# A change to a kernel

A Trainium2 kernel in Tile for eight cores. Each change is traced through the code before it is run; then its result is given, and at the end why.

## The inputs

From the reference program:

~~~python
kernel_name = 'mk_seq_postln_d1_jaxref_r8_c81600'
~~~

The reference program's inputs, by name, type and shape, before any split over the cores:

~~~text
L0_attn_x: bfloat16 [32, 256, 128]
L0_attn_Wq: bfloat16 [512, 128]
L0_attn_Wk: bfloat16 [512, 128]
L0_attn_Wv: bfloat16 [1024, 128]
L0_ffn_w1_w: bfloat16 [512, 128]
L0_ffn_w1_s: bfloat16 [512]
L0_ffn_w2_w: bfloat16 [512, 128]
L0_ffn_w2_s: bfloat16 [512]
L0_ffn_h1_w: bfloat16 [512, 512]
L0_ffn_h1_s: bfloat16 [512]
L0_ffn_h2_w: bfloat16 [512, 512]
L0_ffn_h2_s: bfloat16 [512]
L0_ffn_w3_w: bfloat16 [128, 512]
L0_ffn_w3_s: bfloat16 [128]
~~~

## The kernel

This version passes the check below.

~~~python
from concourse import bass, mybir
from concourse.libnrt import (
    PhysicalAddress,
    get_dma_mask_from_physical,
    logical_to_physical_core_id,
)
from concourse.masks import make_identity
AF = mybir.ActivationFunctionType
ALU = mybir.AluOpType
BF = mybir.dt.bfloat16
F32 = mybir.dt.float32
ET = mybir.EngineType
B, H, EPS = 4, 8, 1e-5
GROUPS = ((0, 1, 2), (3, 4, 5), (6, 7))
BANK = 2048
WARM = 24
ORDER = """
QK_0_0_1/s/0 QK_0_1_1/s/1 QK_0_0_0/v/2 QK_0_1_0/s/3 V_1_0_0/v/4 V_0_1_0/s/5 S_1_1/-/6 QK_0_1_3/v/0 QK_1_0_0/s/1
QK_0_0_2/v/2 V_1_0_1/v/3 V_0_1_1/s/4 V_0_0_1/v/5 S_0_1/-/6 S_0_0/-/0 FH_1_0/-/ QK_0_0_3/v/2 QK_0_1_2/v/4 QK_1_1_1/s/3
V_0_0_0/v/5 V_1_1_1/v/2 S_0_3/-/6 FH_0_2/-/ S_0_2/-/0 V_2_0_0/s/4 FW_0/-/ V_2_0_1/v/3 V_1_1_0/v/5 QK_1_1_2/s/2
PP_0_2/-/6 V_2_1_0/s/3 PP_0_1/-/0 FH_0_1/-/ S_1_2/-/4 S_1_3/-/6 FW_1/-/ PS_0_1/-/ PP_0_0/-/2 QK_1_0_1/s/0 V_3_1_1/s/1
V_3_0_0/s/4 QK_1_0_2/v/5 PS_0_0/-/ PP_1_2/-/6 S_1_0/-/2 PS_0_2/-/ S_2_1/-/0 PS_0_3/-/ QK_1_1_0/v/5 V_3_0_1/v/4
V_2_1_1/v/6 V_3_1_0/s/7 PP_1_1/-/2 PS_1_1/-/ S_2_2/-/4 S_3_2/-/0 LNA_0/-/ PP_1_0/-/6 S_2_0/-/2 PP_2_1/-/4 S_3_1/-/0
LNB_0/-/ S_3_0/-/6 PP_2_0/-/2 PP_3_1/-/4 X1T_0/s/0 PS_1_0/-/ PP_3_0/-/6 PS_1_2/-/ PS_1_3/-/ PS_2_0/-/ LNA_1/-/
QK_1_1_3/s/1 L0_0_1/-/0,2 LNB_1/-/ FH_0_0/-/ FH_0_3/-/ QK_1_0_3/s/3 L0_0_0/-/4,5 HS_3_0/-/1 HS_3_1/-/ FH_1_3/-/
S_2_3/-/6 S_3_3/-/2 HS_2_0/-/0 PP_2_2/-/6 X1T_1/s/4 PP_3_2/-/2 L0_1_0/-/5,4 PS_2_1/-/ L0_1_1/-/6,7 FH_1_2/-/
H1_0_1/-/2 HS_2_1/-/ FH_1_1/-/ LNA_2/-/ FLAG/-/ HS_3_2/-/ LNA_3/-/ H1_0_0/-/3 H1_1_1/-/2 FLAGPE/-/5 FLAGV/-/
H1_1_0/-/3 LNB_2/-/ LNB_3/-/ X1T_2/v/2 IF/-/ H2_1_1/-/0 X1T_3/v/1 L0_2_0/-/4,5 L0_2_1/-/6,7 L0_3_0/-/3,2 L0_3_1/-/1,0
H2_1_0/-/4 FW3/-/ H2_0_0/-/5 L3_1/-/6 H2_0_1/-/4 H1_2_0/-/5 LNC_1/-/ L3_0/-/7 LNC_0/-/ H1_2_1/-/6 H1_3_0/-/7
H2_2_0/-/3 H2_2_1/-/2 H1_3_1/-/1 L3_2/-/0 LND_0/-/ CC/-/ H2J_0_1/-/4 H2J_0_0/-/1 LND_1/-/ H2J_1_0/-/5 GA_0/-/ LNC_2/-/
LND_2/-/ H2J_1_1/-/4 GA_1/-/ L3J_0/-/6 LNCJ_0/-/ L3J_1/-/7 LNCJ_1/-/ LNDJ_0/-/ LNDJ_1/-/ GA_2/-/ GA_3/-/
"""
HEADSUM = (4, 4, 1, 0)
def input_shard_spec():
    return {"L0_attn_x": (("core_a", "core_b", "hbm"), None, None)}
def kernel(tc, ins, outs):
    nc = tc.nc
    out = outs[0]
    x = ins["L0_attn_x"]
    with (
        tc.sbuf_pool(name="const", bufs=1) as cp,
        tc.sbuf_pool(name="work", bufs=2) as wp,
        tc.sbuf_pool(name="pt", bufs=6) as pp,
        tc.psum_pool(name="psum", bufs=1) as ps,
    ):
        uid = [0]
        def bank(b, shape, dt=F32):
            uid[0] += 1
            return ps.tile(shape, dt, name=f"ps{uid[0]}", tag=f"ps{uid[0]}", offset=b * BANK)
        xT = cp.tile([128, B, 256], BF, name="xT")
        xn = cp.tile([128, B, 2, 128], BF, name="xn")
        wqn = cp.tile([128, 4, 128], BF, name="wqn")
        wkn = cp.tile([128, 4, 128], BF, name="wkn")
        wqT = cp.tile([128, 512], BF, name="wqT")
        wkT = cp.tile([128, 512], BF, name="wkT")
        wvT = cp.tile([128, 8, 128], BF, name="wvT")
        wr = [cp.tile([128, 512], BF, name="w1r"), cp.tile([128, 512], BF, name="w2r")]
        hr = [cp.tile([128, 4, 512], BF, name="h1r"), cp.tile([128, 4, 512], BF, name="h2r")]
        w3r = cp.tile([128, 4, 128], BF, name="w3r")
        w1T = cp.tile([128, 512], BF, name="w1T")
        w2T = cp.tile([128, 512], BF, name="w2T")
        h1T = cp.tile([128, 4, 512], BF, name="h1T")
        h2T = cp.tile([128, 4, 512], BF, name="h2T")
        w3T = cp.tile([128, 4, 128], BF, name="w3T")
        srow = [cp.tile([128, n], BF, name=f"srow{i}") for i, n in enumerate((512, 512, 512, 512, 128))]
        def dmaT(o, i):
            nc.sync.dma_start(out=o, in_=i, transpose=True)
        def dma_srow(eng, i):
            sn = ins[f"L0_ffn_{('w1', 'w2', 'h1', 'h2', 'w3')[i]}_s"]
            eng.dma_start(out=srow[i][:], in_=sn.rearrange("(a o) -> a o", a=1).to_broadcast([128, sn.shape[0]]))
        zero = cp.tile([128, 128], BF, name="zero")
        nc.vector.memset(zero[:], 0.0)
        nc.sync.dma_start(out=wqn[:], in_=ins["L0_attn_Wq"].rearrange("(p c) d -> p c d", c=4))
        nc.scalar.dma_start(out=wkn[:], in_=ins["L0_attn_Wk"].rearrange("(p c) d -> p c d", c=4))
        warm = cp.tile([128, 1], F32, name="warm")
        nc.vector.memset(warm[:], 0.0)
        nc.scalar.activation(out=warm[:], in_=warm[:], func=AF.Exp)
        dmaT(xT[:, 0:2].rearrange("d b n -> d (b n)"), x[0:2].rearrange("b n d -> (b n) d"))
        dma_srow(nc.scalar, 2)
        dmaT(wvT[:].rearrange("i c d -> i (c d)"), ins["L0_attn_Wv"][:, :])
        dma_srow(nc.scalar, 3)
        dmaT(xT[:, 2:4].rearrange("d b n -> d (b n)"), x[2:4].rearrange("b n d -> (b n) d"))
        nc.scalar.dma_start(out=xn[:, 0:3], in_=x[0:3].rearrange("b (p j) d -> p b j d", p=128))
        dmaT(hr[0][:], ins["L0_ffn_h1_w"][:, :])
        dmaT(hr[1][:], ins["L0_ffn_h2_w"][:, :])
        dmaT(wr[0][:], ins["L0_ffn_w1_w"][:, :])
        dma_srow(nc.sync, 0)
        dmaT(wr[1][:], ins["L0_ffn_w2_w"][:, :])
        dma_srow(nc.sync, 1)
        dmaT(w3r[:], ins["L0_ffn_w3_w"][:, :])
        dma_srow(nc.sync, 4)
        for r in range(2):
            nc.sync.dma_start(out=xn[64 * r : 64 * r + 64, 3], in_=x[3].rearrange("(j q r) d -> r q j d", j=2, r=2)[r])
        ident = cp.tile([128, 128], BF, name="ident")
        make_identity(nc, ident[:])
        kc = cp.tile([128, 4, 2], F32, name="kc")
        nc.gpsimd.memset(kc[:, :, 0:1], EPS)
        nc.gpsimd.memset(kc[:, :, 1:2], -0.5)
        ones = cp.tile([128, 1], BF, name="ones")
        nc.gpsimd.memset(ones[:], 1.0)
        V = cp.tile([128, B, 2, 8, 129], BF, name="V")
        nc.gpsimd.memset(V[:, :, :, :, 128:129].rearrange("p b m h o -> p (b m h) o"), 1.0)
        g = nc.gpsimd
        def fold_w(i):
            g.tensor_tensor(out=(w1T, w2T)[i][:], in0=wr[i][:], in1=srow[i][:], op=ALU.mult)
        def fold_h(i, ic):
            g.tensor_tensor(out=(h1T, h2T)[i][:, ic, :], in0=hr[i][:, ic, :], in1=srow[2 + i][:], op=ALU.mult)
        def fold_w3():
            g.tensor_tensor(out=w3T[:], in0=w3r[:], in1=srow[4][:].unsqueeze(1).to_broadcast([128, 4, 128]), op=ALU.mult)
        def evac(o, i, eng):
            if eng == "v":
                nc.vector.tensor_copy(out=o, in_=i)
            else:
                nc.scalar.copy(out=o, in_=i)
        QT = cp.tile([128, 4, B, 256], BF, name="QT")
        KT = cp.tile([128, 4, B, 256], BF, name="KT")
        x1 = cp.tile([128, B, 2, 128], BF, name="x1")
        x1T = cp.tile([128, B, 2, 128], BF, name="x1T")
        recv = [cp.tile([128, 8, n, 2, 128], BF, name=f"recv{n}") for n in (2, 1)]
        yj = cp.tile([128, 2, 128], BF, name="yj")
        recv += [cp.tile([64, 7, 2, 128], BF, name=f"recvj{j}") for j in range(2)]
        R = cp.tile([128, B, 2, 8, 1], F32, name="R")
        def fl(t):
            return t.rearrange("p b j d -> p (b j) d")
        def fl2(t):
            return t.rearrange("p b j d -> p (b j d)")
        def xq(b):
            if b < 3:
                return xT[:, b, :].rearrange("d (p j) -> d j p", j=2)
            return xT[:, b, :].rearrange("d (j q r) -> d j r q", j=2, r=2)
        def xk(half):
            return xT[:, 2 * half : 2 * half + 2, :].rearrange("d b n -> d (b n)")
        def qk1(w, half, c, eng, bk):
            wT, dst = ((wqT, QT), (wkT, KT))[w]
            t = bank(bk, [128, 512])
            lhsT = wT[:, 128 * c : 128 * c + 128]
            if w == 1:
                nc.tensor.matmul(t[:], lhsT=lhsT, rhs=xk(half), start=True, stop=True)
            else:
                for i in range(2):
                    nc.tensor.matmul(t[:, 256 * i : 256 * i + 256], lhsT=lhsT, rhs=xq(2 * half + i), start=True, stop=True)
            evac(dst[:, c, 2 * half : 2 * half + 2].rearrange("p b n -> p (b n)"), t[:], eng)
        def v1(b, mb, k, eng, bk):
            t = bank(bk, [128, 4, 128])
            nc.tensor.matmul(t[:].rearrange("p c d -> p (c d)"), lhsT=xT[:, b, 128 * mb : 128 * mb + 128],
                             rhs=wvT[:, 4 * k : 4 * k + 4].rearrange("p c d -> p (c d)"), start=True, stop=True)
            evac(V[:, b, mb, 4 * k : 4 * k + 4, 0:128], t[:], eng)
        def ln_stats(srcs, eps_dve=False, sqrt_act=False):
            n = len(srcs)
            st = wp.tile([128, 4, 6], F32, tag="st", name="st", bufs=4)
            mv = wp.tile([128, 4, 2], F32, tag="mv", name="mv", bufs=4)
            rs = wp.tile([128, 4, 1], F32, tag="rs", name="rs", bufs=4)
            for j in range(n):
                nc.vector.bn_stats(out=st[:, j, :], in_=srcs[j])
            for j in range(n):
                nc.vector.bn_aggr(out=mv[:, j, :], in_=st[:, j, :])
            if sqrt_act:
                nc.scalar.activation(out=rs[:, 0:n], in_=mv[:, 0:n, 1:2], func=AF.Sqrt, bias=kc[:, 0, 0:1])
                nc.vector.reciprocal(out=rs[:, 0:n], in_=rs[:, 0:n])
                return mv, rs
            if eps_dve:
                nc.vector.tensor_scalar(out=rs[:, 0:n], in0=mv[:, 0:n, 1:2], scalar1=EPS, scalar2=None, op0=ALU.add)
            else:
                nc.gpsimd.tensor_tensor(out=rs[:, 0:n], in0=mv[:, 0:n, 1:2], in1=kc[:, 0:n, 0:1], op=ALU.add)
            nc.gpsimd.tensor_tensor(out=rs[:, 0:n], in0=rs[:, 0:n], in1=kc[:, 0:n, 1:2], op=ALU.pow)
            return mv, rs
        def ln_apply(srcs, dsts, mv, rs):
            for j in range(len(srcs)):
                nc.vector.tensor_scalar(out=dsts[j], in0=srcs[j], scalar1=mv[:, j, 0:1], scalar2=rs[:, j],
                                        op0=ALU.subtract, op1=ALU.mult)
        pts, zs, accs, lns = {}, {}, {}, {}
        def scores(b, c, bk):
            t = bank(bk, [128, 2, 2, 256])
            for mb in range(2):
                for hh in range(2):
                    sl = slice(64 * hh, 64 * hh + 64)
                    nc.tensor.matmul(t[:, hh, mb, :], lhsT=KT[sl, c, b, 128 * mb : 128 * mb + 128],
                                     rhs=QT[sl, c, b, :], start=True, stop=True)
            pt = pp.tile([128, 2, 2, 256], BF, tag="pt", name="pt")
            nc.scalar.activation(out=pt[:], in_=t[:], func=AF.Exp)
            pts[b, c] = pt
        def pv(b, gi, bk):
            g = GROUPS[gi]
            n = len(g)
            if b not in zs:
                zs[b] = wp.tile([128, 2, 8, 128], BF, tag="z", name="z", bufs=3)
            t = bank(bk, [128, 2, 512])
            for nb in range(2):
                for s, h in enumerate(g):
                    for mb in range(2):
                        nc.tensor.matmul(t[:, nb, 129 * s : 129 * s + 129],
                                         lhsT=pts[b, h // 2][:, h % 2, mb, 128 * nb : 128 * nb + 128],
                                         rhs=V[:, b, mb, h, :], start=(mb == 0), stop=(mb == 1))
            o = t[:, :, 0 : 129 * n].rearrange("p b (s d) -> p b s d", d=129)
            r = R[:, b, :, g[0] : g[0] + n]
            nc.vector.reciprocal(out=r, in_=o[:, :, :, 128:129])
            nc.vector.tensor_tensor(out=zs[b][:, :, g[0] : g[0] + n, :], in0=o[:, :, :, 0:128],
                                    in1=r.to_broadcast([128, 2, n, 128]), op=ALU.mult)
        zps = {}
        def poolsum(b, i):
            z, g = zs[b], nc.gpsimd
            if HEADSUM[b] == 1:
                if b not in zps:
                    zps[b] = wp.tile([128, 2, 4, 128], BF, tag="zp", name="zp")
                g.tensor_tensor(out=zps[b][:, :, 2 * i : 2 * i + 2], in0=z[:, :, 4 * i : 4 * i + 2], in1=z[:, :, 4 * i + 2 : 4 * i + 4], op=ALU.add)
                return
            if b not in zps:
                zps[b] = wp.tile([128, 2, 4, 128], F32, tag="zq", name="zq")
            q = zps[b]
            if i < 2:
                g.tensor_tensor(out=q[:, :, 2 * i : 2 * i + 2], in0=z[:, :, 4 * i : 4 * i + 2], in1=z[:, :, 4 * i + 2 : 4 * i + 4], op=ALU.add)
            elif i == 2:
                g.tensor_tensor(out=q[:, :, 0:2], in0=q[:, :, 0:2], in1=q[:, :, 2:4], op=ALU.add)
            else:
                a = wp.tile([128, 2, 128], F32, tag="acc", name="acc")
                g.tensor_tensor(out=a[:], in0=q[:, :, 0, :], in1=q[:, :, 1, :], op=ALU.add)
                g.tensor_tensor(out=a[:], in0=a[:], in1=xn[:, b], op=ALU.add)
                accs[b] = a
        def headsum(b, gi, bk=None):
            if gi == 0:
                accs[b] = bank(bk, [128, 2, 128])
                nc.tensor.matmul(accs[b][:], lhsT=ident[:], rhs=xn[:, b], start=True, stop=False)
            if HEADSUM[b] == 1:
                parts, end = [zps[b][:, :, k, :] for k in (2 * gi, 2 * gi + 1)], gi == 1
            else:
                parts, end = [zs[b][:, :, h, :] for h in GROUPS[gi]], gi == 2
            for k, z in enumerate(parts):
                nc.tensor.matmul(accs[b][:], lhsT=ident[:], rhs=z, start=False, stop=(end and k == len(parts) - 1))
        def acc(b):
            return [accs[b][:, j, :] for j in range(2)]
        def ln1_a(b):
            lns[b] = ln_stats(acc(b))
        def ln1_b(b):
            ln_apply(acc(b), [x1[:, b, j, :] for j in range(2)], *lns[b])
        g0 = [wp.tile([128, 4, 512], BF, tag="g0", name=f"g0{i}") for i in range(2)]
        g1 = [wp.tile([128, 4, 512], BF, tag="g1", name=f"g1{i}") for i in range(2)]
        g2 = [wp.tile([128, 4, 512], BF, tag="g2", name=f"g2{i}") for i in range(2)]
        def x1t(b, eng, bk):
            t = bank(bk, [128, 2, 128], BF)
            for j in range(2):
                nc.tensor.transpose(t[:, j, :], x1[:, b, j, :], ident[:])
            evac(x1T[:, b], t[:], eng)
        def l0(b, c, banks):
            rhs = x1T[:, b].rearrange("p j d -> p (j d)")
            ta = bank(banks[0], [128, 2, 256])
            tb = bank(banks[1], [128, 2, 256])
            for t, w in ((ta, w1T), (tb, w2T)):
                for k in range(2):
                    o = 128 * (2 * c + k)
                    nc.tensor.matmul(t[:, k, :], lhsT=w[:, o : o + 128], rhs=rhs, start=True, stop=True)
            th = wp.tile([128, 2, 256], F32, tag="th", name="th", bufs=3)
            nc.scalar.activation(out=th[:], in_=ta[:], func=AF.Tanh, scale=0.5)
            sl = wp.tile([128, 2, 256], F32, tag="sl", name="sl", bufs=3)
            nc.vector.scalar_tensor_tensor(out=sl[:], in0=th[:], scalar=1.0, in1=ta[:], op0=ALU.add, op1=ALU.mult)
            cols = slice(256 * (b % 2), 256 * (b % 2) + 256)
            nc.vector.tensor_tensor(out=g0[b // 2][:, 2 * c : 2 * c + 2, cols], in0=sl[:], in1=tb[:], op=ALU.mult)
        def hidden(src, dst, wT, scale, b, op, bk, lo=0, hi=256):
            cols = slice(256 * (b % 2) + lo, 256 * (b % 2) + hi)
            t = bank(bk, [128, 2, hi - lo])
            for k in range(2):
                o = 128 * (2 * op + k)
                for ic in range(4):
                    nc.tensor.matmul(t[:, k, :], lhsT=wT[:, ic, o : o + 128], rhs=src[b // 2][:, ic, cols],
                                     start=(ic == 0), stop=(ic == 3))
            nc.scalar.activation(out=dst[b // 2][:, 2 * op : 2 * op + 2, cols], in_=t[:], func=AF.Gelu, scale=scale)
        ln2 = {}
        def l3(blocks, bk):
            n = len(blocks)
            t = bank(bk, [128, n, 128])
            for i, (b, j) in enumerate(blocks):
                tb = 2 * (b % 2) + j
                if n == 1:
                    nc.tensor.matmul(t[:, i, :], lhsT=ident[:], rhs=x1[:, b, j, :], start=True, stop=False)
                for ic in range(4):
                    nc.tensor.matmul(t[:, i, :], lhsT=g2[b // 2][:, ic, 128 * tb : 128 * tb + 128],
                                     rhs=w3T[:, ic, :], start=(ic == 0 and n > 1), stop=(ic == 3))
            ln2[blocks[0]] = [t, blocks]
        def ln2_a(key):
            t, blocks = ln2[key]
            if len(blocks) > 1:
                r = wp.tile([128, 2, 128], F32, tag="r2", name="r2", bufs=4)
                nc.vector.tensor_tensor(out=r[:], in0=t[:], in1=x1[:, key[0]], op=ALU.add)
                t = r
            srcs = [t[:, i, :] for i in range(len(blocks))]
            last = key == (3, 1)
            if last:
                nc.scalar.activation(out=warm[:], in_=kc[:, 0, 0:1], func=AF.Sqrt)
            ln2[key] = [srcs, blocks, ln_stats(srcs, eps_dve=True, sqrt_act=last)]
        def ln2_b(key):
            srcs, blocks, mr = ln2[key]
            dsts = [yj[:, j, :] if b == 3 else recv[b // 2][:, 0, b % 2, j, :] for b, j in blocks]
            ln_apply(srcs, dsts, *mr)
        fi = cp.tile([1, 1], mybir.dt.int32, name="fi")
        f3 = cp.tile([128, 1], BF, name="f3")
        fps = []
        def flag_rows():
            Rf = R[:].rearrange("p a b c o -> p (a b c o)")
            f1 = wp.tile([128, 64], F32, tag="f1", name="f1")
            f2 = wp.tile([128, 64], F32, tag="f2", name="f2")
            nc.vector.tensor_scalar(out=f1[:], in0=Rf, scalar1=1e-24, scalar2=None, op0=ALU.is_ge)
            nc.vector.scalar_tensor_tensor(out=f2[:], in0=Rf, scalar=1e24, in1=f1[:], op0=ALU.is_le, op1=ALU.mult)
            nc.vector.tensor_reduce(out=f3[:], in_=f2[:], axis=mybir.AxisListType.X, op=ALU.min)
        def flag_count(bk):
            fps.append(bank(bk, [1, 1]))
            nc.tensor.matmul(fps[0][:], lhsT=f3[:], rhs=ones[:], start=True, stop=True)
        def flag_value():
            nc.vector.tensor_scalar(out=fi[:], in0=fps[0][:], scalar1=127.5, scalar2=None, op0=ALU.is_lt)
        def exact_attention(b, c, z):
            qs = wp.tile([128, 256], BF, tag="qs", name="qs")
            ks = wp.tile([128, 256], BF, tag="ks", name="ks")
            nc.vector.tensor_copy(out=qs[:], in_=QT[:, bass.ds(c, 1), bass.ds(b, 1), :].rearrange("p c b n -> p (c b n)"))
            nc.vector.tensor_copy(out=ks[:], in_=KT[:, bass.ds(c, 1), bass.ds(b, 1), :].rearrange("p c b n -> p (c b n)"))
            for hh in range(2):
                sl, h = slice(64 * hh, 64 * hh + 64), bass.ds(2 * c + hh, 1)
                for nb in range(2):
                    t = bank(0, [128, 256])
                    nc.tensor.matmul(t[:], lhsT=qs[sl, 128 * nb : 128 * nb + 128], rhs=ks[sl, :], start=True, stop=True)
                    nm = wp.tile([128, 1], F32, tag="nm", name="nm")
                    nc.vector.tensor_reduce(out=nm[:], in_=t[:], axis=mybir.AxisListType.X, op=ALU.max)
                    nc.vector.tensor_scalar(out=nm[:], in0=nm[:], scalar1=-1.0, scalar2=None, op0=ALU.mult)
                    pn = wp.tile([128, 256], BF, tag="pn", name="pn")
                    nc.scalar.activation(out=pn[:], in_=t[:], func=AF.Exp, bias=nm[:, 0:1])
                    tt = bank(1, [128, 2, 128], BF)
                    for mb in range(2):
                        nc.tensor.transpose(tt[:, mb, :], pn[:, 128 * mb : 128 * mb + 128], ident[:])
                    pm = wp.tile([128, 2, 128], BF, tag="pm", name="pm")
                    nc.vector.tensor_copy(out=pm[:], in_=tt[:])
                    o = bank(2, [128, 129])
                    for mb in range(2):
                        nc.tensor.matmul(o[:], lhsT=pm[:, mb, :], rhs=V[:, bass.ds(b, 1), mb, h, :].rearrange("p b h d -> p (b h d)"),
                                         start=(mb == 0), stop=(mb == 1))
                    r = wp.tile([128, 1], F32, tag="rr", name="rr")
                    nc.vector.reciprocal(out=r[:], in_=o[:, 128:129])
                    nc.vector.tensor_scalar(out=z[:, nb, h, :].rearrange("p h d -> p (h d)"), in0=o[:, 0:128], scalar1=r[:, 0:1], scalar2=None, op0=ALU.mult)
        def exact_x1():
            with tc.For_i(0, B, 1) as b:
                z = wp.tile([128, 2, 8, 128], BF, tag="z", name="z", bufs=3)
                with tc.For_i(0, 4, 1) as c:
                    exact_attention(b, c, z)
                a = bank(3, [128, 2, 128])
                nc.tensor.matmul(a[:], lhsT=ident[:], rhs=xn[:, bass.ds(b, 1)].rearrange("p b j d -> p (b j) d"), start=True, stop=False)
                for h in range(H):
                    nc.tensor.matmul(a[:], lhsT=ident[:], rhs=z[:, :, h, :], start=False, stop=(h == H - 1))
                srcs = [a[:, j, :] for j in range(2)]
                ln_apply(srcs, [x1[:, bass.ds(b, 1), j, :].rearrange("p b d -> p (b d)") for j in range(2)], *ln_stats(srcs))
        outv = out.rearrange("(r b) (p j) d -> b p r (j d)", b=B, p=128)
        outj = out.rearrange("(r b) (j q t) d -> b j q r (t d)", b=B, j=2, t=2)
        slots = [recv[0][:, 1:8], recv[1][:, 1:8], recv[2][:], recv[3][:]]
        def chunk_sends(i, slot):
            if i < 2:
                return [(recv[i][:, slot + 1].rearrange("p b j d -> p (b j d)"), recv[i][:, 0].rearrange("p b j d -> p (b j d)"))]
            return [(recv[i][:, slot, r], yj[64 * r : 64 * r + 64, i - 2, :]) for r in range(2)]
        def chunk_store(i):
            if i < 2:
                for b in range(2 - i):
                    nc.sync.dma_start(out=outv[2 * i + b], in_=recv[i][:, :, b].rearrange("p s j d -> p s (j d)"))
            else:
                nc.sync.dma_start(out=outj[3][i - 2][:, 1:8, :], in_=recv[i][:].rearrange("q s r d -> q s (r d)"))
        def gather(cc, i):
            for arm in tc.SwitchCoreId([ET.Pool, ET.SP]):
                me = arm.logical % 8
                base = arm.logical - me
                p0 = logical_to_physical_core_id(base, arm.node_id_4, trn_type="TRN2")
                if me == 0:
                    if i == 0:
                        cc.wait_entry_barrier(synchronizes=slots)
                    tot = 0
                    for r in range(1, 8):
                        src = logical_to_physical_core_id(base + r, arm.node_id_4, trn_type="TRN2")
                        tot += len(chunk_sends(i, 0)) * bin(get_dma_mask_from_physical(src, p0)).count("1")
                    cc.wait_inc(cc.sems[i], tot, acquire=[slots[i]])
                    chunk_store(i)
                else:
                    pa0 = PhysicalAddress.from_phys(p0, node_id=arm.node_id_4)
                    m = get_dma_mask_from_physical(arm.pa.phys, p0)
                    for dst, src in chunk_sends(i, me - 1):
                        cc.remote_dma(dst, src, remote_sem=cc.sems[i], pid=pa0.pnc, routing_id=pa0.rid, dma_engine_mask=m)
        with tc.manual_schedule(engines={ET.PE, ET.Activation, ET.DVE, ET.Pool, ET.SP}):
            heat = bank(7, [128, 128])
            for _ in range(WARM):
                nc.tensor.matmul(heat[:], lhsT=zero[:], rhs=zero[:], start=True, stop=True)
            def wtrans(src, dst, bk, eng):
                t = bank(bk, [128, 8, 128], BF)
                for c in range(4):
                    nc.tensor.transpose(t[:, c, :], src[:, c, :], ident[:])
                evac(dst[:].rearrange("d (p c) -> d c p", c=4), t[:, 0:4, :], eng)
            wtrans(wqn, wqT, 6, "s")
            wtrans(wkn, wkT, 7, "v")
            pieces = {
                "QK": lambda a, e, k: qk1(a[1], a[0], a[2], e, k[0]),
                "V": lambda a, e, k: v1(a[0], a[1], a[2], e, k[0]),
                "S": lambda a, e, k: scores(a[0], a[1], k[0]),
                "PP": lambda a, e, k: pv(a[0], a[1], k[0]),
                "PS": lambda a, e, k: poolsum(a[0], a[1]),
                "HS": lambda a, e, k: headsum(a[0], a[1], *k),
                "LNA": lambda a, e, k: ln1_a(a[0]),
                "LNB": lambda a, e, k: ln1_b(a[0]),
                "FH": lambda a, e, k: fold_h(a[0], a[1]),
                "FW": lambda a, e, k: fold_w(a[0]),
                "FW3": lambda a, e, k: fold_w3(),
                "X1T": lambda a, e, k: x1t(a[0], e, k[0]),
                "L0": lambda a, e, k: l0(a[0], a[1], k),
                "H1": lambda a, e, k: hidden(g0, g1, h1T, 0.5, a[0], a[1], k[0]),
                "H2": lambda a, e, k: hidden(g1, g2, h2T, 1.0, a[0], a[1], k[0]),
                "H2J": lambda a, e, k: hidden(g1, g2, h2T, 1.0, 3, a[1], k[0], 128 * a[0], 128 * a[0] + 128),
                "L3": lambda a, e, k: l3([(a[0], 0), (a[0], 1)], k[0]),
                "L3J": lambda a, e, k: l3([(3, a[0])], k[0]),
                "LNC": lambda a, e, k: ln2_a((a[0], 0)),
                "LND": lambda a, e, k: ln2_b((a[0], 0)),
                "LNCJ": lambda a, e, k: ln2_a((3, a[0])),
                "LNDJ": lambda a, e, k: ln2_b((3, a[0])),
                "GA": lambda a, e, k: gather(cc, a[0]),
                "FLAG": lambda a, e, k: flag_rows(),
                "FLAGPE": lambda a, e, k: flag_count(k[0]),
                "FLAGV": lambda a, e, k: flag_value(),
            }
            order = [item.split("/") for item in ORDER.split()]
            order = [(n.split("_")[0], [int(v) for v in n.split("_")[1:]], e, [int(v) for v in k.split(",") if v]) for n, e, k in order]
            cut = [n for n, *_ in order].index("IF")
            for n, a, e, k in order[:cut]:
                pieces[n](a, e, k)
            flag = nc.values_load(fi[0:1, 0:1], min_val=0, max_val=1)
            with tc.If(flag > 0, preferred_fallthrough_block=False):
                exact_x1()
                for n, a, e, k in order[:cut]:
                    if n in ("X1T", "L0", "H1"):
                        pieces[n](a, e, k)
            coll = [n for n, *_ in order].index("CC")
            for n, a, e, k in order[cut + 1 : coll]:
                pieces[n](a, e, k)
            with tc.collective(replica_groups=[list(range(8))], shared_outs=slots, sems=4) as cc:
                for n, a, e, k in order[coll + 1 :]:
                    pieces[n](a, e, k)
                for j in range(2):
                    o = out[3].rearrange("(j q r) d -> j r q d", j=2, r=2)[j]
                    for r in range(2):
                        nc.scalar.dma_start(out=o[r], in_=yj[64 * r : 64 * r + 64, j, :])
~~~

## The check

Each version is built for the chip and then run in the instruction-level simulator with its race detector on. The run must end, and the outputs must be finite and agree with the reference within bounds. A version can fail by a data race, a semaphore race, a deadlock, NaN or inf, wrong values, a read of memory that it has not written, or a refusal by the build. The simulator fills memory that was never written with NaN and refuses most reads of bytes that still belong to an earlier tile. Tile gives a tile its slot at its first write; tiles of one tag take their slots in the order in which the code first writes them, while other ready work may be reordered; a deadlock over slots is found when the kernel is built. The race detector takes semaphore waits and drains, with what follows from them, as order. Queue order serves between TensorE's matmuls and transposes, except in the row-tile case below; on another engine it does not order a compute instruction's write after an earlier compute instruction's read, whatever the distance. It also counts as data races, when nothing orders them, two engines on one PSUM bank and 32-partition quadrant, reads included; two matmuls from different row tiles of one tiling mode into one bank and quadrant; and two Pool instructions in which different Q7 cores both read or both write the same 16 partitions, the cores being counted from each operand's start partition. A wait on an engine's compute instruction covers its earlier compute instructions. Most reads of SBUF or PSUM bytes last written under another tensor's name are refused, padding included.

## Change 1, to the kernel above

~~~diff
--- before.py
+++ after.py
@@ -6,6 +6,7 @@
 )
 from concourse.masks import make_identity
 AF = mybir.ActivationFunctionType
+GELU = AF.Gelu_apprx_tanh
 ALU = mybir.AluOpType
 BF = mybir.dt.bfloat16
 F32 = mybir.dt.float32
@@ -15,22 +16,22 @@
 BANK = 2048
 WARM = 24
 ORDER = """
-QK_0_0_1/s/0 QK_0_1_1/s/1 QK_0_0_0/v/2 QK_0_1_0/s/3 V_1_0_0/v/4 V_0_1_0/s/5 S_1_1/-/6 QK_0_1_3/v/0 QK_1_0_0/s/1
-QK_0_0_2/v/2 V_1_0_1/v/3 V_0_1_1/s/4 V_0_0_1/v/5 S_0_1/-/6 S_0_0/-/0 FH_1_0/-/ QK_0_0_3/v/2 QK_0_1_2/v/4 QK_1_1_1/s/3
-V_0_0_0/v/5 V_1_1_1/v/2 S_0_3/-/6 FH_0_2/-/ S_0_2/-/0 V_2_0_0/s/4 FW_0/-/ V_2_0_1/v/3 V_1_1_0/v/5 QK_1_1_2/s/2
-PP_0_2/-/6 V_2_1_0/s/3 PP_0_1/-/0 FH_0_1/-/ S_1_2/-/4 S_1_3/-/6 FW_1/-/ PS_0_1/-/ PP_0_0/-/2 QK_1_0_1/s/0 V_3_1_1/s/1
-V_3_0_0/s/4 QK_1_0_2/v/5 PS_0_0/-/ PP_1_2/-/6 S_1_0/-/2 PS_0_2/-/ S_2_1/-/0 PS_0_3/-/ QK_1_1_0/v/5 V_3_0_1/v/4
-V_2_1_1/v/6 V_3_1_0/s/7 PP_1_1/-/2 PS_1_1/-/ S_2_2/-/4 S_3_2/-/0 LNA_0/-/ PP_1_0/-/6 S_2_0/-/2 PP_2_1/-/4 S_3_1/-/0
-LNB_0/-/ S_3_0/-/6 PP_2_0/-/2 PP_3_1/-/4 X1T_0/s/0 PS_1_0/-/ PP_3_0/-/6 PS_1_2/-/ PS_1_3/-/ PS_2_0/-/ LNA_1/-/
-QK_1_1_3/s/1 L0_0_1/-/0,2 LNB_1/-/ FH_0_0/-/ FH_0_3/-/ QK_1_0_3/s/3 L0_0_0/-/4,5 HS_3_0/-/1 HS_3_1/-/ FH_1_3/-/
-S_2_3/-/6 S_3_3/-/2 HS_2_0/-/0 PP_2_2/-/6 X1T_1/s/4 PP_3_2/-/2 L0_1_0/-/5,4 PS_2_1/-/ L0_1_1/-/6,7 FH_1_2/-/
-H1_0_1/-/2 HS_2_1/-/ FH_1_1/-/ LNA_2/-/ FLAG/-/ HS_3_2/-/ LNA_3/-/ H1_0_0/-/3 H1_1_1/-/2 FLAGPE/-/5 FLAGV/-/
-H1_1_0/-/3 LNB_2/-/ LNB_3/-/ X1T_2/v/2 IF/-/ H2_1_1/-/0 X1T_3/v/1 L0_2_0/-/4,5 L0_2_1/-/6,7 L0_3_0/-/3,2 L0_3_1/-/1,0
-H2_1_0/-/4 FW3/-/ H2_0_0/-/5 L3_1/-/6 H2_0_1/-/4 H1_2_0/-/5 LNC_1/-/ L3_0/-/7 LNC_0/-/ H1_2_1/-/6 H1_3_0/-/7
-H2_2_0/-/3 H2_2_1/-/2 H1_3_1/-/1 L3_2/-/0 LND_0/-/ CC/-/ H2J_0_1/-/4 H2J_0_0/-/1 LND_1/-/ H2J_1_0/-/5 GA_0/-/ LNC_2/-/
-LND_2/-/ H2J_1_1/-/4 GA_1/-/ L3J_0/-/6 LNCJ_0/-/ L3J_1/-/7 LNCJ_1/-/ LNDJ_0/-/ LNDJ_1/-/ GA_2/-/ GA_3/-/
+QK_0_0_1/s/0 QK_0_1_2/s/1 QK_0_1_1/v/2 QK_0_1_3/s/3 QK_0_1_0/s/4 QK_0_0_0/s/5 V_1_1_1/v/6 QK_0_0_2/s/7 QK_1_0_1/s/0
+V_0_1_0/v/1 V_0_1_1/v/2 QK_0_0_3/s/3 V_0_0_1/v/4 S_0_2/-/6 S_0_1/-/0 V_0_0_0/v/5 QK_1_1_2/v/3 V_1_0_0/v/2 V_2_1_1/v/4
+S_0_0/-/6 V_1_0_1/s/5 PP_0_1/-/0 S_0_3/-/2 S_1_3/-/6 PP_0_0/-/4 V_1_1_0/v/0 S_1_1/-/2 V_2_1_0/s/1 PP_0_2/-/6 S_1_2/-/4
+FW_1/-/ SC/-/ FW_0/-/ S_1_0/-/2 QK_1_1_3/v/0 PS_0_0/-/ PS_0_1/-/ QK_1_0_2/s/1 PS_0_2/-/ QK_1_1_1/v/6 V_2_0_0/v/7
+PP_1_1/-/4 QK_1_0_3/s/0 S_2_1/-/2 PP_1_2/-/6 QK_1_0_0/s/1 PS_0_3/-/ QK_1_1_0/v/0 PS_1_1/-/ S_2_2/-/4 LNA_0/-/
+V_2_0_1/s/2 PP_1_0/-/6 PS_1_0/-/ S_2_3/-/0 PS_1_2/-/ PS_1_3/-/ LNB_0/v/ S_2_0/-/4 PP_2_1/-/2 V_3_1_0/s/6 S_3_1/-/0
+V_3_1_1/v/7 PP_2_2/-/4 V_3_0_1/s/6 PS_2_1/-/ PP_2_0/-/2 LNA_1/-/ X1T_0/s/7 V_3_0_0/s/0 S_3_2/-/4 LNB_1/p/ L0_0_0/v/1,6
+S_3_0/-/2 PS_2_0/-/ L0_0_1/p/0,7 PP_3_1/-/4 PS_2_2/-/ PS_2_3/-/ PP_3_0/-/2 X1T_1/s/1 PS_3_0/-/ S_3_3/-/6 L0_1_0/v/0,1
+L0_1_1/v/4,5 LNA_2/-/ PP_3_2/-/6 FLAG/-/ PS_3_1/-/ H1_0_0/-/2 H1_0_1/-/3 H1_1_0/-/0 H1_1_1/-/1 LNB_2/v/ FLAGPE/-/4
+FLAGV/-/ PS_3_2/-/ PS_3_3/-/ LNA_3/-/ LNB_3/v/ X1T_2/s/0 IF/-/ FW3/-/ H2_1_0/-/5 H2_0_0/-/4 H2_0_1/-/2 H2_1_1/-/3
+L0_2_1/p/6,2 L0_2_0/v/7,1 X1T_3/s/0 L3_0/-/3 L3_1/-/5 L0_3_1/p/2,4 L0_3_0/v/6,7 H1_2_0/-/1 H1_2_1/-/2 CC/-/ LNC_0/-/
+LNC_1/-/ H1_3_1/-/4 LND_1/-/ LND_0/-/ H2_2_0/-/0 H2_2_1/-/1 H1_3_0/-/6 L3_2/-/7 H2J_0_1/-/3 H2J_0_0/-/6 H2J_1_0/-/2
+GA_0/-/ LNC_2/-/ LND_2/-/ H2J_1_1/-/3 L3J_0/-/5 GA_1/-/ LNCJ_0/-/ L3J_1/-/4 LNCJ_1/-/ LNDJ_0/-/ LNDJ_1/-/ GA_2/-/
+GA_3/-/
 """
-HEADSUM = (4, 4, 1, 0)
+HEADSUM = (4, 4, 4, 4)
 def input_shard_spec():
     return {"L0_attn_x": (("core_a", "core_b", "hbm"), None, None)}
 def kernel(tc, ins, outs):
@@ -59,14 +60,14 @@
         w3r = cp.tile([128, 4, 128], BF, name="w3r")
         w1T = cp.tile([128, 512], BF, name="w1T")
         w2T = cp.tile([128, 512], BF, name="w2T")
-        h1T = cp.tile([128, 4, 512], BF, name="h1T")
-        h2T = cp.tile([128, 4, 512], BF, name="h2T")
         w3T = cp.tile([128, 4, 128], BF, name="w3T")
-        srow = [cp.tile([128, n], BF, name=f"srow{i}") for i, n in enumerate((512, 512, 512, 512, 128))]
+        srow = [cp.tile([128, n], BF, name=f"srow{i}") for i, n in enumerate((512, 512, 128))]
+        scol = cp.tile([128, 2, 4], BF, name="scol")
+        hs = cp.tile([128, 2, 4], F32, name="hs")
         def dmaT(o, i):
             nc.sync.dma_start(out=o, in_=i, transpose=True)
         def dma_srow(eng, i):
-            sn = ins[f"L0_ffn_{('w1', 'w2', 'h1', 'h2', 'w3')[i]}_s"]
+            sn = ins[f"L0_ffn_{('w1', 'w2', 'w3')[i]}_s"]
             eng.dma_start(out=srow[i][:], in_=sn.rearrange("(a o) -> a o", a=1).to_broadcast([128, sn.shape[0]]))
         zero = cp.tile([128, 128], BF, name="zero")
         nc.vector.memset(zero[:], 0.0)
@@ -76,19 +77,19 @@
         nc.vector.memset(warm[:], 0.0)
         nc.scalar.activation(out=warm[:], in_=warm[:], func=AF.Exp)
         dmaT(xT[:, 0:2].rearrange("d b n -> d (b n)"), x[0:2].rearrange("b n d -> (b n) d"))
-        dma_srow(nc.scalar, 2)
+        dma_srow(nc.scalar, 0)
         dmaT(wvT[:].rearrange("i c d -> i (c d)"), ins["L0_attn_Wv"][:, :])
-        dma_srow(nc.scalar, 3)
+        dma_srow(nc.scalar, 1)
         dmaT(xT[:, 2:4].rearrange("d b n -> d (b n)"), x[2:4].rearrange("b n d -> (b n) d"))
         nc.scalar.dma_start(out=xn[:, 0:3], in_=x[0:3].rearrange("b (p j) d -> p b j d", p=128))
+        dmaT(wr[0][:], ins["L0_ffn_w1_w"][:, :])
+        dmaT(wr[1][:], ins["L0_ffn_w2_w"][:, :])
+        dmaT(w3r[:], ins["L0_ffn_w3_w"][:, :])
+        dma_srow(nc.sync, 2)
         dmaT(hr[0][:], ins["L0_ffn_h1_w"][:, :])
         dmaT(hr[1][:], ins["L0_ffn_h2_w"][:, :])
-        dmaT(wr[0][:], ins["L0_ffn_w1_w"][:, :])
-        dma_srow(nc.sync, 0)
-        dmaT(wr[1][:], ins["L0_ffn_w2_w"][:, :])
-        dma_srow(nc.sync, 1)
-        dmaT(w3r[:], ins["L0_ffn_w3_w"][:, :])
-        dma_srow(nc.sync, 4)
+        for i in range(2):
+            nc.sync.dma_start(out=scol[:, i], in_=ins[f"L0_ffn_h{i + 1}_s"].rearrange("(c p) -> p c", p=128))
         for r in range(2):
             nc.sync.dma_start(out=xn[64 * r : 64 * r + 64, 3], in_=x[3].rearrange("(j q r) d -> r q j d", j=2, r=2)[r])
         ident = cp.tile([128, 128], BF, name="ident")
@@ -103,10 +104,11 @@
         g = nc.gpsimd
         def fold_w(i):
             g.tensor_tensor(out=(w1T, w2T)[i][:], in0=wr[i][:], in1=srow[i][:], op=ALU.mult)
-        def fold_h(i, ic):
-            g.tensor_tensor(out=(h1T, h2T)[i][:, ic, :], in0=hr[i][:, ic, :], in1=srow[2 + i][:], op=ALU.mult)
+        def scales():
+            g.tensor_scalar(out=hs[:, 0], in0=scol[:, 0], scalar1=0.5, scalar2=None, op0=ALU.mult)
+            g.tensor_scalar(out=hs[:, 1], in0=scol[:, 1], scalar1=1.0, scalar2=None, op0=ALU.mult)
         def fold_w3():
-            g.tensor_tensor(out=w3T[:], in0=w3r[:], in1=srow[4][:].unsqueeze(1).to_broadcast([128, 4, 128]), op=ALU.mult)
+            g.tensor_tensor(out=w3T[:], in0=w3r[:], in1=srow[2][:].unsqueeze(1).to_broadcast([128, 4, 128]), op=ALU.mult)
         def evac(o, i, eng):
             if eng == "v":
                 nc.vector.tensor_copy(out=o, in_=i)
@@ -164,9 +166,9 @@
                 nc.gpsimd.tensor_tensor(out=rs[:, 0:n], in0=mv[:, 0:n, 1:2], in1=kc[:, 0:n, 0:1], op=ALU.add)
             nc.gpsimd.tensor_tensor(out=rs[:, 0:n], in0=rs[:, 0:n], in1=kc[:, 0:n, 1:2], op=ALU.pow)
             return mv, rs
-        def ln_apply(srcs, dsts, mv, rs):
+        def ln_apply(srcs, dsts, mv, rs, e=nc.vector):
             for j in range(len(srcs)):
-                nc.vector.tensor_scalar(out=dsts[j], in0=srcs[j], scalar1=mv[:, j, 0:1], scalar2=rs[:, j],
+                e.tensor_scalar(out=dsts[j], in0=srcs[j], scalar1=mv[:, j, 0:1], scalar2=rs[:, j],
                                         op0=ALU.subtract, op1=ALU.mult)
         pts, zs, accs, lns = {}, {}, {}, {}
         def scores(b, c, bk):
@@ -229,9 +231,9 @@
         def acc(b):
             return [accs[b][:, j, :] for j in range(2)]
         def ln1_a(b):
-            lns[b] = ln_stats(acc(b))
-        def ln1_b(b):
-            ln_apply(acc(b), [x1[:, b, j, :] for j in range(2)], *lns[b])
+            lns[b] = ln_stats(acc(b), eps_dve=True)
+        def ln1_b(b, eng):
+            ln_apply(acc(b), [x1[:, b, j, :] for j in range(2)], *lns[b], nc.gpsimd if eng == "p" else nc.vector)
         g0 = [wp.tile([128, 4, 512], BF, tag="g0", name=f"g0{i}") for i in range(2)]
         g1 = [wp.tile([128, 4, 512], BF, tag="g1", name=f"g1{i}") for i in range(2)]
         g2 = [wp.tile([128, 4, 512], BF, tag="g2", name=f"g2{i}") for i in range(2)]
@@ -240,7 +242,7 @@
             for j in range(2):
                 nc.tensor.transpose(t[:, j, :], x1[:, b, j, :], ident[:])
             evac(x1T[:, b], t[:], eng)
-        def l0(b, c, banks):
+        def l0(b, c, eng, banks):
             rhs = x1T[:, b].rearrange("p j d -> p (j d)")
             ta = bank(banks[0], [128, 2, 256])
             tb = bank(banks[1], [128, 2, 256])
@@ -250,19 +252,21 @@
                     nc.tensor.matmul(t[:, k, :], lhsT=w[:, o : o + 128], rhs=rhs, start=True, stop=True)
             th = wp.tile([128, 2, 256], F32, tag="th", name="th", bufs=3)
             nc.scalar.activation(out=th[:], in_=ta[:], func=AF.Tanh, scale=0.5)
-            sl = wp.tile([128, 2, 256], F32, tag="sl", name="sl", bufs=3)
-            nc.vector.scalar_tensor_tensor(out=sl[:], in0=th[:], scalar=1.0, in1=ta[:], op0=ALU.add, op1=ALU.mult)
+            ab = wp.tile([128, 2, 256], F32, tag="ab", name="ab", bufs=3)
+            nc.vector.tensor_tensor(out=ab[:], in0=ta[:], in1=tb[:], op=ALU.mult)
             cols = slice(256 * (b % 2), 256 * (b % 2) + 256)
-            nc.vector.tensor_tensor(out=g0[b // 2][:, 2 * c : 2 * c + 2, cols], in0=sl[:], in1=tb[:], op=ALU.mult)
-        def hidden(src, dst, wT, scale, b, op, bk, lo=0, hi=256):
+            e = nc.gpsimd if eng == "p" else nc.vector
+            e.scalar_tensor_tensor(out=g0[b // 2][:, 2 * c : 2 * c + 2, cols], in0=th[:], scalar=1.0, in1=ab[:], op0=ALU.add, op1=ALU.mult)
+        def hidden(src, dst, i, b, op, bk, lo=0, hi=256):
             cols = slice(256 * (b % 2) + lo, 256 * (b % 2) + hi)
             t = bank(bk, [128, 2, hi - lo])
             for k in range(2):
                 o = 128 * (2 * op + k)
                 for ic in range(4):
-                    nc.tensor.matmul(t[:, k, :], lhsT=wT[:, ic, o : o + 128], rhs=src[b // 2][:, ic, cols],
+                    nc.tensor.matmul(t[:, k, :], lhsT=hr[i][:, ic, o : o + 128], rhs=src[b // 2][:, ic, cols],
                                      start=(ic == 0), stop=(ic == 3))
-            nc.scalar.activation(out=dst[b // 2][:, 2 * op : 2 * op + 2, cols], in_=t[:], func=AF.Gelu, scale=scale)
+            for k in range(2):
+                nc.scalar.activation(out=dst[b // 2][:, 2 * op + k, cols], in_=t[:, k, :], func=GELU, scale=hs[:, i, 2 * op + k : 2 * op + k + 1])
         ln2 = {}
         def l3(blocks, bk):
             n = len(blocks)
@@ -394,15 +398,15 @@
                 "PS": lambda a, e, k: poolsum(a[0], a[1]),
                 "HS": lambda a, e, k: headsum(a[0], a[1], *k),
                 "LNA": lambda a, e, k: ln1_a(a[0]),
-                "LNB": lambda a, e, k: ln1_b(a[0]),
-                "FH": lambda a, e, k: fold_h(a[0], a[1]),
+                "LNB": lambda a, e, k: ln1_b(a[0], e),
                 "FW": lambda a, e, k: fold_w(a[0]),
                 "FW3": lambda a, e, k: fold_w3(),
+                "SC": lambda a, e, k: scales(),
                 "X1T": lambda a, e, k: x1t(a[0], e, k[0]),
-                "L0": lambda a, e, k: l0(a[0], a[1], k),
-                "H1": lambda a, e, k: hidden(g0, g1, h1T, 0.5, a[0], a[1], k[0]),
-                "H2": lambda a, e, k: hidden(g1, g2, h2T, 1.0, a[0], a[1], k[0]),
-                "H2J": lambda a, e, k: hidden(g1, g2, h2T, 1.0, 3, a[1], k[0], 128 * a[0], 128 * a[0] + 128),
+                "L0": lambda a, e, k: l0(a[0], a[1], e, k),
+                "H1": lambda a, e, k: hidden(g0, g1, 0, a[0], a[1], k[0]),
+                "H2": lambda a, e, k: hidden(g1, g2, 1, a[0], a[1], k[0]),
+                "H2J": lambda a, e, k: hidden(g1, g2, 1, 3, a[1], k[0], 128 * a[0], 128 * a[0] + 128),
                 "L3": lambda a, e, k: l3([(a[0], 0), (a[0], 1)], k[0]),
                 "L3J": lambda a, e, k: l3([(3, a[0])], k[0]),
                 "LNC": lambda a, e, k: ln2_a((a[0], 0)),
~~~

### Trace

1. The diff, in order.
 - `GELU` becomes `AF.Gelu_apprx_tanh`.
 - `ORDER` is rewritten: banks, engines, `SC` added, `FH`/`HS` gone, `CC` before `LNC_0`.
 - `HEADSUM` is all 4, so every batch uses `zq` and `acc` in SBUF.
 - `h1T`/`h2T` go, `srow` has three rows, and `scol` [128,2,4] BF and `hs` [128,2,4] F32 are new.
 - DMAs are reordered, with two strided `scol` loads.
 - `scales()` runs on Pool and `fold_w3` uses `srow[2]`.
 - `ln_apply` takes an engine, `ln1_a` uses `eps_dve`, and `ln1_b` may run on Pool.
 - `l0` replaces `sl` by `ab` = ta*tb, with the last operation on DVE or Pool.
 - `hidden` reads `hr[i]` and issues two activations with a [128,1] scale.

2. Are producers before consumers for the scores? `QK_half_w_c` fills half, tensor w, chunk c. S_0_2 needs QK_0_0_2 and QK_0_1_2, both in the first line. S_0_3 needs QK_0_0_3, which precedes it. S_2_1 needs QK_1_0_1 (first line) and QK_1_1_1 (before PP_1_1). S_2_2 needs QK_1_0_2 and QK_1_1_2; S_2_3 needs QK_1_0_3 and QK_1_1_3; S_2_0 needs QK_1_0_0 and QK_1_1_0. All come earlier, and all 16 QK items occur once.

3. The V items: PP_0_1 needs heads 3 to 5, so V_0_0_0, V_0_0_1, V_0_1_0 and V_0_1_1, all printed before it. PP_1_1 follows V_1_1_0, the last of batch 1. PP_2_1 follows V_2_0_1. PP_3_1 follows V_3_0_0. There are 16 V items, none missing.

4. Can `pt` (bufs=6) deadlock? First writes: S_0_2, S_0_1, S_0_0, S_0_3, S_1_3, S_1_1, S_1_2, S_1_0, S_2_1, S_2_2, S_2_3, S_2_0, S_3_1, S_3_2, S_3_0, S_3_3. The seventh, S_1_2, needs S_0_2 free; PP_0_1 came earlier. The eighth needs S_0_1: PP_0_1 and PP_0_0 are done. The eleventh, S_2_3, can take the slot of S_1_2: PP_1_1 is earlier. The twelfth can take that of S_1_3: PP_1_2 is earlier. The fifteenth, S_3_0, can take that of S_2_2: PP_2_1 is earlier. The last, S_3_3, can take that of S_2_3: PP_2_2 is earlier. No release lies behind its waiter.

5. `z` (3 slots): PP_3_1 takes batch 0's slot, whose last readers PS_0_0 and PS_0_1 are earlier. `zq` (2): PS_2_1 follows PS_0_3; PS_3_0 follows PS_1_3. `acc` (2): PS_2_3 needs LNB_0, placed before S_2_0; PS_3_3 needs LNB_1/p, placed before L0_0_0. Both precede.

6. Does each poolsum read written heads? PS_b_0 reads heads 0 to 3, PS_b_1 heads 4 to 7. PS_2_1 follows PP_2_1 and PP_2_2; PS_2_0 follows PP_2_0; PS_3_0 follows PP_3_1 and PP_3_0; PS_3_1 follows PP_3_2. Steps 2 and 3 of each batch follow both. No NaN source here.

7. Does Pool touch PSUM? With HEADSUM 4, `accs[b]=a` is an F32 SBUF tile, so LNB_1/p reads `acc`, `mv`, `rs` and writes `x1`, all SBUF. L0 on "p" reads `th` and `ab`, both SBUF, and writes `g0`. `scales` reads `scol` and writes `hs`. The Trainium skill (PSUM page) forbids GpSimd only a PSUM operand. Every new Pool operand starts at partition 0, so each Q7 core keeps its own 16 partitions.

8. Does the new `ab` race with Tanh? Formerly the DVE read of `ta` waited for `th`. Now `in_=ta[:]` on ScalarE and `in0=ta[:]` on DVE have no data edge, and two engines reading one bank count as a conflict. Both read the same tile `ta`, however, and Tile's bank tracker serializes any same-bank pair of two engines within a tensor, reads included. `th` and `ab` then reach the final operation by ordinary RAW edges. DVE takes two PSUM inputs in `ab`: ta and tb.

9. That last fact needs testing. `nc.vector.tensor_tensor(out=ab[:], in0=ta[:], in1=tb[:], op=ALU.mult)` has `ta = bank(banks[0], ...)` and `tb = bank(banks[1], ...)`, both from `ps`. Both tensor inputs lie in PSUM. The old code had `th` (SBUF) with `ta`, then `sl` (SBUF) with `tb`, one PSUM input each. The Trainium skill's "PSUM — Partial Sum Buffer" states that a VectorE instruction may take at most one tensor input from PSUM, and that the chip reads the second as zeros with no error. So the instruction breaks a hardware rule in every L0 call, first in L0_0_0 with banks 1 and 6. No branch avoids it.

10. Do other DVE operations share this? `pv` uses `o` in PSUM with `r` from `R` in SBUF. `ln2_a` uses `t` with `x1` in SBUF. `ln_apply` in `LNDJ` has one PSUM tensor and SBUF pointer scalars. Only `ab` does.

11. What form would the failure take? A builder check of operands refuses it; without one, a chip-faithful model gives ab=0, g0=0, and the feed-forward vanishes, hence finite wrong values. Which applies is not printed; the operand is illegal in either case.

12. PSUM reuse: only L3 and FLAGPE tiles live past their piece. L3_0 in bank 3 and L3_1 in bank 5 meet banks 2, 4, 6, 7, 1, 2 before LNC_0/LNC_1. L3_2 in bank 7 meets 3, 6, 2. L3J_0 in 5 meets 3 and 4. FLAGPE in 4 is read at once. Clean.

13. `hidden`: output chunk 2*op+k, partition p, is feature 128*chunk+p, matching `"(c p) -> p c"`. The factor 0.5 is in `hs[:, 0]`. SC precedes H1_0_0. The strided source costs one descriptor per element, 512 in all, well under the limit. The tanh gelu differs slightly from the erf form.

14. Collective: LND_0 and LND_1 write `recv[0][:, 0]`, outside the shared slots 1 to 7, before GA_0; LND_2 is before GA_1. The If body reruns X1T_0 to 2, L0_0/1 and H1_0/1, while X1T_3 comes later. Nothing stale.

15. Weighed: scheduling, slots and banks hold. The one certain fault is the two-PSUM-input `tensor_tensor` in `l0`, present in every build. As an operand the hardware rules do not allow, it is forecast to be met first as a build refusal, with wrong values as the alternative. A pass remains possible only if both the build and the simulator admit two PSUM inputs.

Verdict before the run: the build refuses it (chance of passing: 30 in 100).

### Result

The version was refused by the build.

~~~text
AssertionError: tensor_tensor: in0 and in1 cannot both be in PSUM; an instruction reads at most one non-scalar input from PSUM (copy one to SBUF first)
~~~

## Trying a fix

Step 9 found this fault: the refused `tensor_tensor` is the `ab` product in `l0`, whose `in0` is `ta` and `in1` is `tb`, both PSUM banks. One factor must reach SBUF first; `ab` can hold `tb`, and as step 10 says, no other line repeats the slip.

~~~diff
--- before.py
+++ after.py
@@ -254,5 +254,6 @@
             nc.scalar.activation(out=th[:], in_=ta[:], func=AF.Tanh, scale=0.5)
             ab = wp.tile([128, 2, 256], F32, tag="ab", name="ab", bufs=3)
-            nc.vector.tensor_tensor(out=ab[:], in0=ta[:], in1=tb[:], op=ALU.mult)
+            nc.vector.tensor_copy(out=ab[:], in_=tb[:])
+            nc.vector.tensor_tensor(out=ab[:], in0=ta[:], in1=ab[:], op=ALU.mult)
             cols = slice(256 * (b % 2), 256 * (b % 2) + 256)
             e = nc.gpsimd if eng == "p" else nc.vector
~~~

The copy reads only `tb` from PSUM and the product only `ta`, so the refusal goes. The in-place product reads and writes `ab` at the same elements and takes no new space. Pool still multiplies from SBUF. The refusal may hide a second fault: `scalar_tensor_tensor` on Pool has not been tried. A pass is more likely than not. Chance of passing: 74 in 100.

The patched version was refused by the build.

~~~text
ValueError: I-623: Engine Pool is invalid for TensorScalarPtr instruction. Must be DVE. A scalar_tensor_tensor runs only on the Vector engine (DVE), and the compiler refuses the program. Use nc.vector.scalar_tensor_tensor
~~~

### A second try, on top of the first

The run shows the first fault gone: the two-PSUM refusal is absent, and one it hid now shows. `I-623` names a TensorScalarPtr on Pool, which the message ties to `scalar_tensor_tensor`, a Vector-only operation. The sole such call that can reach Pool is the last of `l0`, where `e` is `nc.gpsimd` for `eng == "p"`: L0_0_1, L0_2_1 and L0_3_1. Change 1 moved it there; before, it ran on `nc.vector`. Step 7 checked only memory space, not the operation. A repair needs operations Pool takes: (th + 1) * ab equals th * ab + ab, two `tensor_tensor` calls like those of `poolsum`. This keeps the change's split between engines; moving `e` to DVE would drop it. LNB_1/p issues `tensor_scalar`, a different call, and stays.

~~~diff
--- before.py
+++ after.py
@@ -257,6 +257,10 @@
             nc.vector.tensor_tensor(out=ab[:], in0=ta[:], in1=ab[:], op=ALU.mult)
             cols = slice(256 * (b % 2), 256 * (b % 2) + 256)
-            e = nc.gpsimd if eng == "p" else nc.vector
-            e.scalar_tensor_tensor(out=g0[b // 2][:, 2 * c : 2 * c + 2, cols], in0=th[:], scalar=1.0, in1=ab[:], op0=ALU.add, op1=ALU.mult)
+            o = g0[b // 2][:, 2 * c : 2 * c + 2, cols]
+            if eng == "p":
+                nc.gpsimd.tensor_tensor(out=th[:], in0=th[:], in1=ab[:], op=ALU.mult)
+                nc.gpsimd.tensor_tensor(out=o, in0=th[:], in1=ab[:], op=ALU.add)
+            else:
+                nc.vector.scalar_tensor_tensor(out=o, in0=th[:], scalar=1.0, in1=ab[:], op0=ALU.add, op1=ALU.mult)
         def hidden(src, dst, i, b, op, bk, lo=0, hi=256):
             cols = slice(256 * (b % 2) + lo, 256 * (b % 2) + hi)
~~~

Every `scalar_tensor_tensor` now runs on DVE, and Pool gets only `tensor_tensor` mult and add on SBUF, kinds already used in the passing kernel. `th` is rewritten in place and adds no space; all operands start at partition 0, so no Q7 cores cross. The sum rounds slightly differently where `th` nears -1. Chance of passing: 74 in 100.

The patched version passed the check.

The pass confirms both moves: `tb` staged in `ab`, and Pool's product and sum. It also shows `LNB_1/p`, the `scol` loads and `GELU` admitted; the patched version was not run on a chip. The patch cures both faults, at the price of one more DVE operation in each `l0` and one more Pool operation in its "p" calls. "Step 7 checked only memory space" is false: it also checked start partitions.

## Why change 1 failed

Two rules decide the case. A Vector instruction may take at most one tensor input from PSUM; the first refusal states this, and the Trainium skill's "PSUM — Partial Sum Buffer" gives the same rule. The original kernel kept to it by computing `sl` from `th` in SBUF and `ta`, then `g0` from `sl` in SBUF and `tb`.

The second rule comes from the second refusal: `scalar_tensor_tensor` belongs to the Vector engine alone. The original kernel issued it only through `nc.vector`. Having every operand in SBUF is therefore necessary for a Pool compute instruction but not sufficient, since the operation must be one that Pool takes.

Both are rules about single instructions, so neither order nor a wait could satisfy them. The build stopped at each fault in turn, and no program existed until both were mended.

The trace in hindsight. The verdict was right. Step 9 decided it, and step 11's doubt is settled: the builder does check these operands. Step 15's "The one certain fault" is false, since the second refusal showed another that step 7 passed over.

Two side counts are false, neither touching the verdict. Step 12: "L3J_0 in 5 meets 3 and 4"; `H2J_1_1/-/3` stands before `L3J_0/-/5`, so only `L3J_1/-/4` follows it. Step 13: "512 in all"; `scol` is filled by two loads of 128 × 4 elements, so 1024 in all.

Step 11's guess at wrong values was not run. The refusals said nothing of slots, `hs` or the collective; the patched version passed with them as change 1 wrote them.

To carry over. When a Vector expression over two matmul outputs is regrouped, check for each new instruction which memory each tensor input lies in: `(th + 1) * ta * tb` is legal in the old grouping and illegal once `ta * tb` is formed first with both factors still in PSUM. When an instruction moves to another engine, check also that the engine takes the operation.
